# A change to a kernel

A Trainium2 kernel in raw Bass. Each change is traced through the code before it is run; then its result is given, and at the end why.

## The inputs

The reference program's inputs, by name, type and shape:

~~~text
x: float32 [4, 512, 512]
ctx_2048: float32 [4, 1024, 512]
g_xattn: float32 [1]
g_ffn: float32 [1]
L0_xattn_wq: float32 [512, 512]
L0_xattn_bq: float32 [512]
L0_xattn_wkv: float32 [1024, 512]
L0_xattn_bkv: float32 [1024]
L0_xattn_wp: float32 [512, 512]
L0_xattn_bp: float32 [512]
L0_ffn_gate_w: float32 [512, 1536]
L0_ffn_up_w: float32 [512, 1536]
L0_ffn_down_w: float32 [1536, 512]
L0_ffn_gate_scale: float32 [1536]
L0_ffn_up_scale: float32 [1536]
L0_ffn_down_scale: float32 [512]
~~~

## The kernel

This version passes the check below. Parts that the changes do not touch are left out, as marked.

~~~python
from contextlib import ExitStack
import numpy as np
import concourse.bass as bass
from concourse import mybir
ALU = mybir.AluOpType
ACT = mybir.ActivationFunctionType
AX = mybir.AxisListType
F32 = mybir.dt.float32
F16 = mybir.dt.float16
BF16 = mybir.dt.bfloat16
U16 = mybir.dt.uint16
P = 128
B, N, C = 4, 512, 512
M = 1024
H, DH = 16, 32
F = 1536
HG = P // DH
G = H // HG
CT, NT, MT, FT = C // P, N // P, M // P, F // P
SCALE = 1.0 / float(np.sqrt(DH))
EPS = 1e-5
ROUND = 1.5 * 2.0 ** 23
CMAX = 60000.0
FREE_RING, HEAD_RING = (0, 1, 2, 3), (0, 4, 5, 1, 2, 3)
O_BANK, DEN_BANK, PAIR = 4, 5, 6
DIFF, DIFF0 = 4, 2
# ... lines 27 to 36 stand in the diff
CHAIN_LAST = (["DEN"] + [f"O{t}" for t in range(NT)] + [f"OQT{c}" for c in range(CT)]
              + [f"PROJ{t}" for t in range(NT)] + [f"X2T{c}" for c in range(CT)])
CHAIN = (["V0"] + CHAIN_LAST[0:5] + ["V1", "V2", "V3"] + CHAIN_LAST[5:9] + ["V4"] + CHAIN_LAST[9:13]
         + ["V5", "V6", "V7"] + TURNED + CHAIN_LAST[13:])
PARTS = 2 * NT
# ... lines 42 to 49 stand in the diff
SINGLES = len(DIFFS) - _first
UNIT_MIDS0.update({SINGLES + 2: [("W", 0, 0)], SINGLES + 3: [("W", 1, 0)]})
UNIT_STEPS0[1] = UNIT_STEPS0[1] + [("K", 2, 0)]
UNIT_STEPS0[7] = UNIT_STEPS0[7] + [("K", 3, 0)]
UNIT_LIST0 = [s for u in range(G * MT) for s in UNIT_MIDS0.get(u, []) + UNIT_STEPS0[u]]
def slot(n):
    g, i = divmod(n, PARTS)
    turned = [("S", g - 1, 0)] if i == 1 and g else []
    halved = [("K", 0, 0)] if n == 0 else [("K", g + 1, 0)] if i == 1 and g < G - 1 else []
    before = [("R",) + DIFFS[n - 1][1:]] if n else []
    return turned + before + halved + DIFFS[n:n + 1] if n else halved + DIFFS[:1]
DOWN_AT = {"DOWN0": (2, 6, 10), "DOWN1": (2, 6, 10), "DOWN2": (2, 6), "DOWN3": (1, 8)}
DOWN_AT_LATE = {"DOWN0": (1, 4, 7, 10)}
def beside_products(gates, downs):
    places = [f"K{n}" for n in range(2, 8)] + [f"GU{k}" for k in gates] + [n for n in downs for _ in downs[n]]
    assert len(places) == len(DIFFS) + 2
    steps = {}
    for n, name in enumerate(places):
        steps.setdefault(name, []).append(slot(n) if n <= len(DIFFS) else [("S", G - 1, 0)])
    return steps
LATE = range(1, NT)
AHEAD = [beside_products([k for k in range(2 * FT) if k % 4 != 3], DOWN_AT)] * (B - 2)
AHEAD += [beside_products(range(2 * FT), DOWN_AT_LATE), {}]
GU_SEQ, DOWN_SEQ = [f"GU{i}" for i in range(2 * FT)], [f"DOWN{t}" for t in range(NT)]
def ffn_seq(b):
    seq = []
    for name in GU_SEQ + (DOWN_SEQ[:1] if b == B - 2 else DOWN_SEQ):
        tops = [f"TOP{s[1]}" for part in AHEAD[b].get(name, []) for s in part if s[0] == "S"]
# ... lines 78 to 88 left out
D_BANK = [{n: k % 8 if k < len(CHAIN) else FREE_RING[(k - len(CHAIN)) % 4] for k, n in enumerate(seq)}
          for seq in D_SEQ[:B - 1]]
_banks = (0, 1, 2, 3, 4, 5, 7, 0, 1, 2, 3, 4, 6, 5, 7, 0)
D_BANK.append({n: _banks[k] if k < len(_banks) else (k + 1) % 8 for k, n in enumerate(D_SEQ[B - 1])})
AHEAD_UNITS = ((11, 13, 15, 17, 19) + tuple(range(SINGLES, SINGLES + 8)), (3,) + tuple(range(8, 25)))
AHEAD_EARLY = (2, 2)
STREAM0 = [s for n in A_SEQ0 for part in STEPS0.get(n, []) for s in part] + UNIT_LIST0
assert [s for s in STREAM0 if s[0] == "D"] == DIFFS
STREAM0 = [s for s in STREAM0 if s[0] in "RSW"]
STREAM = [("R",) + s[1:] for s in DIFFS]
# ... lines 99 to 107 left out
assert _frees == B * len(DIFFS)
UNITS = G * MT
P_RING = (2, 3)
ADDED = (tuple(range(MT - 1)),) * G
ADD_HEADS = 2
ADD_PARTS = HG // ADD_HEADS
ADD_UNITS = [g * MT + t for g in range(G) for t in ADDED[g][1:]]
# ... lines 115 to 119 left out
W_STEPS = 3 * (C * F // P // WCH)
# ... lines 121 to 136 left out
X_COPIES = 1 + CT
# ... lines 138 to 141 left out
def a_count(name):
    return A_SEQ0.index(name) + 1
def by_act(name):
    return name[0] == "V"
def v_out_count(name):
    return int(name[1:]) + 1
def a_free_count(name):
    assert not by_act(name)
    return sum(n[0] not in "SX" and not by_act(n) for n in A_SEQ0[:A_SEQ0.index(name) + 1])
def hi_count(b, name):
    return b * len(HI_SEQ) + (HI_SEQ0 if b == 0 else HI_SEQ).index(name) + 1
def by_dve(name):
    return name[:2] not in ("OQ", "GU", "SX", "XT")
# ... lines 155 to 167 left out
def copies_count(b, name):
    return b * X_COPIES + TURNED.index(name) + 1
# ... lines 170 to 173 left out
def added(b, u):
    return b > 0 and u % MT in ADDED[u // MT]
def add_count(b, u, j):
    at = u + 1 if u % MT == 0 else u
# ... lines 178 to 188 left out
def diff_count(b, s):
    return b * len(DIFFS) + DIFFS.index(s) + 1
# ... lines 191 to 195 left out
def last_cols(half):
    return slice(half * C // LAST_PARTS, (half + 1) * C // LAST_PARTS)
# ... lines 198 to 206 left out
def build(nc, ctxT, x, wq, wkvT, wp, gate_w, up_w, down_w, bqT, bkT, bv, bp, gsT, usT, ds,
          g_x, g_f, out):
    with ExitStack() as ctx:
# ... lines 210 to 220 left out
        wkv_hi = sb("wkv_hi", [P, CT, 2 * C], F16)
        wkv_lo = sb("wkv_lo", [P, CT, 2 * C], F16)
        wqT = sb("wqT", [P, CT, C], BF16)
        wpT = sb("wpT", [P, CT, C], BF16)
        w_gate = sb("w_gate", [P, CT, F], F16)
        w_up = sb("w_up", [P, CT, F], F16)
        w_down = sb("w_down", [P, FT, C], F16)
        bv_bc = sb("bv_bc", [P, C])
        swp_bc = sb("swp_bc", [P, C])
        bp_bc = sb("bp_bc", [P, C])
        ds_bc = sb("ds_bc", [P, C])
# ... lines 232 to 245 left out
        ctx_hi = sb("ctx_hi", [P, CT, M], F16)
        ctx_lo = sb("ctx_lo", [P, CT, M], F16)
        kdiff = acc[:, 3, :].bitcast(F16).rearrange("p (s n) -> p s n", s=2)
        xres = sb("xres", [P, NT, C])
        x_last = wkv_lo[:, :, :].rearrange("p c n -> p (c n)").bitcast(F32).rearrange("p (t n) -> p t n", t=NT)
# ... lines 251 to 253 left out
        vv = sb("vv", [P, MT, C])
        kst = sb("kst", [P, 2, HG, M], F16)
        qst = sb("qst", [P, 2, HG, N], F16)
        xs = sb("xs", [P, NT, C])
        xq = sb("xq", [P, NT, C], BF16)
# ... lines 259 to 281 left out
        bv_rows = r1[0:DH + 1, 3, 0:C // 2].bitcast(F16)
        ones = r1[0:DH + 1, 3, C // 2:C // 2 + P // 2].bitcast(F16)
        sx_bc = r1[:, 0, :]
# ... lines 285 to 295 left out
        wst = w_up[:, :, :].rearrange("p c f -> p (c f)").bitcast(F32)[:, 0:CT * C].rearrange("p (t c) -> p t c", t=CT)
# ... lines 297 to 306 left out
        rows_ready, wv_low, xr_ready, x_copied = (
            sem("rows_ready"), sem("wv_low"), sem("xr_ready"), sem("x_copied"))
        pool_setup, dve_setup, act_setup, pe_setup, split_hi, pre_step = (
            sem("pool_setup"), sem("dve_setup"), sem("act_setup"), sem("pe_setup"), sem("split_hi"), sem("pre_step"))
        w_loaded = [sem("w_loaded0"), sem("w_loaded1"), sem("w_loaded2"), sem("w_loaded3")]
        rows_set = sem("rows_set")
        bv_set, v_out = sem("bv_set"), sem("v_out")
# ... lines 314 to 318 left out
        a_full, a_free, a_hi, qt_ready = sem("a_full"), sem("a_free"), sem("a_hi"), sem("qt_ready")
        dve_step, var_ready, rstd_ready = sem("dve_step"), sem("var_ready"), sem("rstd_ready")
        xq_ready, diag_ready, oy_ready, oq_ready, oqt_copied, x2_ready = (
            sem("xq_ready"), sem("diag_ready"), sem("oy_ready"), sem("oq_ready"), sem("oqt_copied"), sem("x2_ready"))
# ... lines 323 to 331 left out
        def bank(n, rows=P, dt=F32):
            v = ps[0:rows, n, :]
            return v if dt == F32 else v.bitcast(dt)
        def kept(b, n):
            return kept0[n % 2] if b == 0 else kept1[:, 2 * (n % 2):2 * (n % 2) + 2, :]
        def f2_at(b, part, i):
# ... lines 338 to 340 left out
            return (ctx_hi, ctx_lo, wkv_hi)[k][:, n // 2, n % 2 * N:(n % 2 + 1) * N]
        def gated(b, i):
            return (i, slice(0, N)) if b < B - 1 else (i % FT, slice(i // FT * HALF, (i // FT + 1) * HALF))
        def turned_half(c):
            return bank(A_BANK[f"XT{c}"], dt=BF16)[:, c % 2 * N:(c % 2 + 1) * N]
# ... lines 346 to 370 left out
        def _(sp):
            wkv_rows = wkvT.rearrange("(c p) o -> p c o", p=P)
            ctx_rows = ctxT[0].rearrange("(c p) m -> p c m", p=P)
            for k, chunks in enumerate(CHUNKS0):
                sp.dma_start(wkst[:, chunks, 0:C], wkv_rows[:, chunks, 0:C]).then_inc(wk_in[k], 16)
# ... lines 376 to 381 left out
            sp.dma_start(wkst[:, :, C:2 * C], wkv_rows[:, :, C:2 * C]).then_inc(wv_in, 16)
# ... lines 383 to 389 left out
            def load_weights(upto):
                for k in range(loads[0], upto):
                    if W_BEFORE[k] is not None:
# ... lines 393 to 401 left out
            def stack(dst_of, sources, g, upto=(0, 0, 0)):
                for dst4, src in enumerate(sources):
# ... lines 404 to 429 left out
            sp.wait_ge(a_free, a_free_count("K1"))
            stack(kst, (khi, khi, klo), 0)
            sp.wait_ge(a_free, a_free_count("Q0"))
            stack(qst, (qhi, qlo, qhi), 0)
            load_weights(W_AHEAD["keys1"])
            sp.wait_ge(a_free, a_free_count("K3"))
# ... lines 436 to 440 left out
            sp.wait_ge(a_free, a_free_count("Q1"))
# ... lines 442 to 444 left out
            for b in range(B):
                for g in range(2, G):
                    if b == 0:
                        load_weights(W_AHEAD[f"stack{g}"])
                    sp.wait_ge(s_full, exp_count(b, (g - 1) * MT - 1, HG - 1))
# ... lines 450 to 460 left out
                if b < B - 1:
                    sp.wait_ge(d_free, d_free_count(b, "Q0"))
# ... lines 463 to 491 left out
        def _(pool):
# ... lines 493 to 507 left out
            def split_ctx(b, c):
# ... lines 509 to 511 left out
                cols = slice(c * CTX_CHUNK, (c + 1) * CTX_CHUNK)
                nc.gpsimd.tensor_tensor(ctx_hi[:, :, cols], cf[:, :, :],
# ... lines 514 to 516 left out
                nc.gpsimd.tensor_tensor(ctx_lo[:, :, cols], cf[:, :, :], ctx_hi[:, :, cols],
                                        ALU.subtract).then_inc(ctx_ready, 1)
                pool.wait_ge(ctx_ready, n)
            def inverse_deviation(n, tiles=slice(0, NT)):
# ... lines 521 to 534 left out
            for c in range(CT):
                pool.wait_ge(split_hi, 3 * CT + c + 1)
                nc.gpsimd.tensor_tensor(wkv_lo[:, c, C:2 * C], wkst[:, c, C:2 * C], wkv_hi[:, c, C:2 * C],
                                        ALU.subtract).then_inc(wv_low, 1)
            pool.wait_ge(dve_setup, DVE_LOW)
            pool.wait_ge(split_hi, 3 * CT)
            nc.gpsimd.memset(ones[:, :], 1.0).then_inc(bv_set, 1)
            nc.gpsimd.memset(bv_rows[:, :], 0.0).then_inc(bv_set, 1)
            pool.wait_ge(consts_in, 5 * 16)
            for n, row in enumerate((0, DH)):
                pool.wait_ge(bv_set, 2 + n)
                nc.gpsimd.tensor_tensor(bv_rows[row:row + 1, :], bv_bc[row:row + 1, :],
                                        zero[row:row + 1, 0:1].broadcast_to([1, C]), ALU.add).then_inc(bv_set, 1)
            pool.wait_ge(bv_set, 4)
            nc.gpsimd.tensor_tensor(bv_rows[DH:DH + 1, :], bv_bc[DH:DH + 1, :], bv_rows[DH:DH + 1, :],
                                    ALU.subtract).then_inc(bv_set, 1)
            pool.wait_ge(bv_set, 5)
# ... lines 552 to 559 left out
            def first_units():
                for k in range(W_STEPS - W_LATE):
                    if k == W_EARLY:
                        pool.wait_ge(a_full, a_count(f"V{MT - 1}"))
# ... lines 564 to 577 left out
            for b in range(B):
# ... lines 579 to 587 left out
                else:
                    for h in range(2):
                        inverse_deviation(variance_of_x2(b) + h, slice(2 * h, 2 * h + 2))
# ... lines 591 to 609 left out
        def _(act):
            act.wait_ge(pool_setup, 3)
            nc.scalar.activation(table[:, :], zero[:, :], ACT.Tanh)
            for c in range(CT):
                act.wait_ge(wk_in[min(c, 2)], 16)
                nc.scalar.copy(wkv_hi[:, c, 0:C], wkst[:, c, 0:C]).then_inc(split_hi, 1)
                act.wait_ge(c0_in[min(c, 2)], 16)
                nc.scalar.copy(ctx_hi[:, c, 0:512], cst[:, c, 0:512]).then_inc(split_hi, 1)
            act.wait_ge(c0_in[len(CHUNKS0)], 16)
            for c in range(CT):
                nc.scalar.copy(ctx_hi[:, c, 512:1024], cst[:, c, 512:1024]).then_inc(split_hi, 1)
            def integer_rows(base, tiles=range(CT)):
                for t in tiles:
                    act.wait_ge(dve_setup, base + 6 + 2 * (t + 1))
                    nc.scalar.activation(wrows[:, t, :], wst[:, t, :], ACT.Copy, bias=-ROUND).then_inc(rows_ready, 1)
            def x_turned(full, count_of, bank_of):
                act.wait_ge(full, count_of("SX"))
                nc.scalar.copy(sx_bc, bank(bank_of("SX"))).then_inc(x_copied, 1)
                for c in range(CT):
                    act.wait_ge(full, count_of(f"XT{c}"))
                    nc.scalar.copy(xqT[:, c, :], bank(bank_of(f"XT{c}"), dt=BF16)[:, 0:N]).then_inc(x_copied, 1)
            def q_half(n, ct):
                act.wait_ge(qt_ready, n * CT + ct + 1)
                nc.scalar.activation(qhi[:, ct, :], qt[:, ct % 2, :], ACT.Identity,
                                     bias=bq_c[:, ct:ct + 1]).then_inc(a_hi, 1)
            def k_half(full, count, bank_no, n):
                ct, half = divmod(n, 2)
                act.wait_ge(full, count)
                nc.scalar.activation(khi[:, ct, half * 512:(half + 1) * 512], bank(bank_no),
                                     ACT.Identity, bias=bk_c[:, ct:ct + 1]).then_inc(a_hi, 1)
            def first_k_halves(names):
                for name in names:
                    k_half(a_full, a_count(name), A_BANK[name], int(name[1:]))
            act.wait_ge(biases_in, 2 * 16)
            first_k_halves(K_SEQ0[:6])
            act.wait_ge(dve_setup, DVE_WQ)
            for t in range(CT):
                nc.scalar.activation(wst[:, t, :], wst[:, t, :], ACT.Copy, bias=ROUND,
                                     scale=small[:, CT + t:CT + t + 1]).then_inc(wq_raised, 1)
            for t in range(CT):
                act.wait_ge(wq_raised, t + 1)
                nc.scalar.activation(wrows[:, t, :], wst[:, t, :], ACT.Copy, bias=-ROUND).then_inc(rows_ready, 1)
            act.wait_ge(wv_in, 16)
            for c in range(CT):
                nc.scalar.copy(wkv_hi[:, c, C:2 * C], wkst[:, c, C:2 * C]).then_inc(split_hi, 1)
            act.wait_ge(pe_setup, 1)
            for half in range(2):
                nc.scalar.copy(wqT[:, 2 * half:2 * half + 2, :], bank(6 + half, dt=BF16).rearrange(
                    "p (c n) -> p c n", c=2)).then_inc(wq_turned, 1)
            for t in range(NT):
# ... lines 660 to 670 stand in the diff
            def differences(b, steps):
                for s in steps:
                    if s[0] != "D":
                        continue
                    n, first_bank = DIFFS.index(s), diff_bank(b, s)
                    act.wait_ge(diff_full, diff_count(b, s))
                    if n >= 2:
                        act.wait_ge(m_free, FREE_AFTER[b, ("R",) + DIFFS[n - 2][1:]])
                    nc.scalar.activation(kept(b, n), ps[:, first_bank:first_bank + 2, :], ACT.Relu,
                                         scale=2.0).then_inc(diff_kept, 1)
            for c in range(CT):
                if c == CT - 1:
                    for part in STEPS0[f"Q{c}"]:
                        differences(0, part)
                q_half(0, c)
            for name in A_SEQ0[-MT:]:
                for part in STEPS0.get(name, []):
                    differences(0, part)
                if by_act(name):
                    act.wait_ge(a_full, a_count(name))
                    nc.scalar.copy(vv[:, int(name[1:]), :], bank(A_BANK[name])).then_inc(v_out, 1)
            def projection_weights(u):
                if u in WP_ROWS:
                    half = WP_ROWS.index(u)
                    integer_rows(DVE_WP, range(2 * half, 2 * half + 2))
                if ("W", 0, 0) in UNIT_MIDS0.get(u, []):
# ... lines 697 to 701 left out
                    for half in range(2):
                        nc.scalar.copy(wpT[:, 2 * half:2 * half + 2, :], bank(PAIR + half, dt=BF16).rearrange(
# ... lines 704 to 709 left out
            for b in range(B):
                nc.scalar.activation(table[:, :], zero[:, :], ACT.Exp)
                for u in range(UNITS):
                    g, t = divmod(u, MT)
# ... lines 714 to 726 left out
                    if t == 0 and g > 0:
                        act.wait_ge(o_full, b * G + g)
                        nc.scalar.copy(oT[:, g - 1, :], bank(O_BANK)).then_inc(o_out, 1)
# ... lines 730 to 732 left out
                nc.scalar.copy(denT, bank(DEN_BANK)).then_inc(den_out, 1)
                nc.scalar.copy(oT[:, G - 1, :], bank(O_BANK)).then_inc(o_out, 1)
                nc.scalar.activation(table[:, :], zero[:, :], ACT.Silu)
                if b < B - 1:
                    for t in range(NT):
                        act.wait_ge(xr_ready, (b + 1) * NT + t + 1)
                        nc.scalar.activation(xq[:, t, :], xs[:, t, :], ACT.Copy, bias=-ROUND).then_inc(xq_ready, 1)
                    act.wait_ge(ctx_ready, (b + 1) * CHUNKS)
                    for t in range(NT):
                        nc.scalar.activation(diag[:, t * P:(t + 1) * P], identf[:, :], ACT.Copy,
                                             scale=sx_in[:, t:t + 1]).then_inc(diag_ready, 1)
                def rounded_outputs(tiles):
                    for t in tiles:
                        act.wait_ge(oy_ready, b * NT + t + 1)
                        nc.scalar.activation(oq[:, t, :], onrm[:, t, :], ACT.Copy, bias=-ROUND).then_inc(oq_ready, 1)
                def x2_half(h):
                    cols = slice(h * HALF, (h + 1) * HALF)
                    for p in range(2):
                        name = f"X2H{h}{p}"
                        act.wait_ge(d_full, d_full_count(b, name))
                        nc.scalar.copy(x2T[:, 0, 2 * p:2 * p + 2, cols], bank(d_bank(b, name)).rearrange(
                            "p (c n) -> p c n", c=2)).then_inc(x2_hi, 1)
                if b < B - 1:
                    rounded_outputs(range(NT))
                    for c in range(CT):
                        act.wait_ge(d_full, d_full_count(b, f"OQT{c}"))
                        nc.scalar.copy(oqT[:, c, :], bank(d_bank(b, f"OQT{c}"), dt=BF16)[:, 0:N]).then_inc(oqt_copied, 1)
                    x_turned(d_full, lambda name: d_full_count(b, name), lambda name: d_bank(b, name))
                    for c in range(CT):
                        act.wait_ge(d_full, d_full_count(b, f"X2T{c}"))
                        nc.scalar.copy(x2T[:, 0, c, :], bank(d_bank(b, f"X2T{c}"))).then_inc(x2_hi, 1)
                else:
                    for h in range(2):
                        rounded_outputs(range(2 * h, 2 * h + 2))
                        act.wait_ge(d_full, d_full_count(b, f"OQH{h}"))
                        nc.scalar.copy(oqT[:, :, h * HALF:(h + 1) * HALF], bank(d_bank(b, f"OQH{h}"), dt=BF16).rearrange(
# ... lines 769 to 779 left out
                def f_split(i):
                    if i == 0 and b < B - 1:
                        act.wait_ge(d_free, d_free_count(b, f"Q{CT - 1}"))
                    tile, cols = gated(b, i)
                    act.wait_ge(fu_ready, b * FT + i + 1)
                    nc.scalar.copy(f2_at(b, 0, tile)[:, cols], fus[:, i % 2, 0:cols.stop - cols.start]).then_inc(f_hi, 1)
                for i in gates(b):
                    name = f"GU{2 * i}"
                    tile, cols = gated(b, i)
                    width = slice(0, cols.stop - cols.start)
# ... lines 790 to 804 left out
        def _(dve):
# ... lines 806 to 840 left out
            def raised(src, tiles, after):
                for t, n in zip(tiles, after):
# ... lines 843 to 860 left out
            def half_scales(tiles):
# ... lines 862 to 865 left out
                part = slice(tiles[0], tiles[-1] + 1)
# ... lines 867 to 869 left out
            def half_moments(src, tiles, after):
# ... lines 871 to 878 left out
                part = slice(tiles[0], tiles[-1] + 1)
                nc.vector.tensor_scalar(mv[:, part, 1], mv[:, part, 1], EPS, None, ALU.add).then_inc(var_ready, 1)
            def whole(parts):
                for _ in parts:
                    pass
            def scale_diagonals():
                for t in range(NT):
                    nc.vector.tensor_scalar(diag[:, t * P:(t + 1) * P], identf[:, :], sx_in[:, t:t + 1], None,
                                            ALU.mult).then_inc(diag_ready, 1)
            def x_ahead(n):
# ... lines 889 to 900 left out
                for part in halves:
                    ends.update(zip(part, scaled(xs, part)))
# ... lines 903 to 910 left out
            def k_low(b, n, bank_no, free):
                ct, half = divmod(n, 2)
                cols = slice(half * 512, (half + 1) * 512)
# ... lines 914 to 917 left out
            def q_scaled(n, src):
                nc.vector.scalar_tensor_tensor(
                    out=qt[:, n % 2, :], in0=src, scalar=sw_q[:, n:n + 1], in1=sx_bc,
                    op0=ALU.mult, op1=ALU.mult).then_inc(qt_ready, 1)
            def q_low(b, n, free):
                dve.wait_ge(a_hi, hi_count(b, f"Q{n}"))
                nc.vector.scalar_tensor_tensor(out=qlo[:, n, :], in0=qt[:, n % 2, :], scalar=bq_c[:, n:n + 1],
                                               in1=qhi[:, n, :], op0=ALU.add, op1=ALU.subtract).then_inc(free, 1)
# ... lines 926 to 929 left out
            def maxima(b, steps):
                for s in steps:
# ... lines 932 to 937 left out
                    if kind == "S" and b == 0:
# ... lines 939 to 942 left out
                    if kind == "S":
# ... lines 944 to 949 left out
                    dve.wait_ge(diff_kept, b * len(DIFFS) + n + 1)
# ... lines 951 to 956 left out
            def add_unit(b, u):
                if u not in ADD_UNITS:
                    return
                g = u // MT
                first = u % MT == ADDED[g][1]
# ... lines 962 to 969 left out
                    if first:
                        q = p_slot(b, u - 1, j)
                        other = prob[:, q:q + ADD_HEADS, :]
                    else:
                        other = sums
                        dve.wait_ge(p_dve, add_count(b, ADD_UNITS[ADD_UNITS.index(u) - 1], j))
                    nc.vector.tensor_tensor(sums, other, prob[:, p:p + ADD_HEADS, :], ALU.add).then_inc(p_dve, 1)
            def ctx_low(c, cols):
                chain(nc.vector.tensor_tensor(ctx_lo[:, c, cols], cst[:, c, cols], ctx_hi[:, c, cols],
                                              ALU.subtract), False)
            for c in range(CT):
                dve.wait_ge(split_hi, 2 * c + 1)
                chain(nc.vector.tensor_tensor(wkv_lo[:, c, 0:C], wkst[:, c, 0:C], wkv_hi[:, c, 0:C], ALU.subtract), False)
                dve.wait_ge(split_hi, 2 * c + 2)
                ctx_low(c, slice(0, 512))
            for c in range(CT):
                dve.wait_ge(split_hi, 2 * CT + c + 1)
                ctx_low(c, slice(512, 1024))
            dve.wait_ge(xs_in, 16)
            whole(moments(xs))
            def first_lows(names):
                for name in names:
                    k_low(0, int(name[1:]), A_BANK[name], a_free)
            dve.wait_ge(biases_in, 2 * 16)
# ... lines 994 to 1000 stand in the diff
            dve.wait_ge(xn_ready, NT)
            first_scales = scales(xs, sx_in)
            next(first_scales)
            dve.wait_ge(rows_ready, CT)
            nc.vector.tensor_scalar(wrows[:, :, :], wrows[:, :, :], 127.0, -127.0, ALU.min, ALU.max).then_inc(wq_clipped, 1)
            whole(first_scales)
            for ins in raised(xs, range(NT), scaled(xs, range(NT))):
# ... lines 1008 to 1014 stand in the diff
                for t in range(CT):
                    chain(nc.vector.tensor_scalar(wdiag[:, t * P:(t + 1) * P], identf[:, :], sw_p[:, t:t + 1], None,
                                                  ALU.mult), False)
                assert setup[0] == DVE_SETUP, setup[0]
            w_next = [0]
            def w_magnitudes():
                k = w_next[0]
                if k == W_STEPS:
                    return
                w_next[0] += 1
                w, mag = w_in[W_BUFFER[k]], w_mag[W_BUFFER[k]]
                dve.wait_ge(w_loaded[W_BUFFER[k]], 16 * W_COUNT[k])
                if W_BEFORE[k] is not None:
                    dve.wait_ge(w_done, W_BEFORE[k] + 1)
                nc.vector.tensor_scalar(mag.bitcast(U16), w.bitcast(U16).rearrange("p (n h) -> p n h", h=2)[:, :, 1],
                                        0x7F80, None, ALU.bitwise_and).then_inc(w_mask, 1)
                dve.wait_ge(w_mask, k + 1)
                nc.vector.tensor_scalar(mag, mag, 2.0 ** -6, 1.5 * 2.0 ** 20, ALU.max, ALU.mult).then_inc(w_magnitude, 1)
            def v_tile(full, count, bank_no, free, mt):
                dve.wait_ge(full, count)
                nc.vector.tensor_tensor(vv[:, mt, :], bank(bank_no), bv_bc[:, :], ALU.add).then_inc(free, 1)
            def down_tile(b, t, at, name):
                dve.wait_ge(d_full, d_full_count(at, name))
                if t >= 2:
                    dve.wait_ge(x_done, b * NT + t - 1)
                nc.vector.tensor_tensor(down[:, t % 2, :], bank(d_bank(at, name)), ds_bc[:, :],
                                        ALU.mult).then_inc(d_free, 1)
                dve.wait_ge(d_free, d_free_count(at, name))
# ... lines 1043 to 1049 stand in the diff
                dve.wait_ge(a_full, a_count(f"Q{n}"))
                q_scaled(n, bank(A_BANK[f"Q{n}"]))
                if n == 1:
                    first_lows(K_SEQ0[7:])
# ... lines 1054 to 1065 stand in the diff
                last = b == B - 1
                if b == 0:
                    ahead = x_ahead(1)
                for u in range(UNITS):
                    g, t = divmod(u, MT)
                    if b == 0:
                        maxima(0, UNIT_MIDS0.get(u, []))
                        maxima(0, UNIT_STEPS0[u])
                    if b == 0 and u in WP_UNITS:
                        next(wp_parts, None)
                    if not last and u in AHEAD_UNITS[b > 0]:
                        next(ahead, None)
                    if b > 0:
                        add_unit(b, u)
                    for _ in range(W_UNITS[u] if b == 0 else 0):
                        w_magnitudes()
                if not last:
                    assert next(ahead, "end") == "end"
                def next_v(*tiles):
                    for mt in tiles:
                        if not last:
                            v_tile(d_full, d_full_count(b, f"V{mt}"), d_bank(b, f"V{mt}"), d_free, mt)
                next_v(0)
                dve.wait_ge(d_full, d_full_count(b, "DEN"))
                for t in range(NT):
# ... lines 1091 to 1114 left out
                def x2_low(h):
                    cols = slice(h * HALF, (h + 1) * HALF)
# ... lines 1117 to 1121 left out
                def late_magnitudes(n):
                    for _ in range(n if b == 0 else 0):
                        w_magnitudes()
                if last:
# ... lines 1126 to 1177 left out
                if not last:
                    dve.wait_ge(x_copied, copies_count(b + 1, "SX"))
                    for n in range(CT):
                        name = f"Q{n}"
                        dve.wait_ge(d_full, d_full_count(b, name))
                        if n >= 2:
                            dve.wait_ge(d_free, d_free_count(b, f"Q{n - 2}"))
                        q_scaled(n, bank(d_bank(b, name)))
                        if n >= 1:
                            q_low(b + 1, n - 1, d_free)
                    q_low(b + 1, CT - 1, d_free)
# ... lines 1189 to 1192 left out
                for i in gates(b):
                    name = f"GU{2 * i + 1}"
                    tile, cols = gated(b, i)
                    width = slice(0, cols.stop - cols.start)
# ... lines 1197 to 1205 left out
                    if last and i == X2_BEHIND - 1:
# ... lines 1207 to 1210 left out
                for t in range(NT):
# ... lines 1212 to 1214 left out
                    for part in AHEAD[b].get(name, []):
                        if part == [("S", G - 1, 0)] and ahead:
                            for _ in range(AHEAD_EARLY[0]):
                                next(ahead)
                        maxima(b + 1, part)
                    if last and t == NT - 1:
                        continue
                    down_tile(b, t, b, name)
                if last:
                    dve.wait_ge(x_done, B * NT - 2)
                    for half in range(LAST_PARTS):
                        cols, at = last_cols(half), bank(d_bank(b, f"DOWN{NT - 1}") if half == 0 else LAST_BANK)
                        dve.wait_ge(d_full, d_full_count(b, f"DOWN{NT - 1}") + half)
                        nc.vector.tensor_tensor(down[:, 1, cols], at[:, cols], ds_bc[:, cols], ALU.mult).then_inc(d_free, 1)
                        dve.wait_ge(d_free, d_free_count(b, f"DOWN{NT - 1}") + half)
                        rows = residual(b, NT - 1)[:, cols]
                        nc.vector.tensor_tensor(rows, rows, down[:, 1, cols], ALU.add).then_inc(x_done, 1)
                for _ in range(AHEAD_EARLY[1] if ahead else 0):
                    next(ahead)
        @block.tensor
        def _(pe):
            def turn(out, blocks, last=None):
                for k, r in enumerate(blocks):
                    ident = identf if r.dtype == F32 else identb
                    mm = nc.tensor.transpose(out[:, k * P:(k + 1) * P], r, ident[:, :])
                if last is not None:
                    mm.then_inc(last, 1)
                return mm
            def turn_weights(first_bank):
                for c in range(CT):
                    out = bank(first_bank + c // 2, dt=BF16)[:, (c % 2) * C:(c % 2 + 1) * C]
                    mm = turn(out, [wrows[:, t, c * P:(c + 1) * P] for t in range(CT)])
# ... lines 1247 to 1253 stand in the diff
                        mm.then_inc(last, 1)
                    elif between and (k + 1) % every == 0:
                        between.pop(0)()
                assert not between
            def v_product(out, mt, last, between=(), bias=()):
                m = slice(mt * P, (mt + 1) * P)
# ... lines 1260 to 1265 stand in the diff
                terms = [t for k in range(CT) for t in (
                    (wkv_hi[:, k, o], ctx_hi[:, k, m]), (wkv_hi[:, k, o], ctx_lo[:, k, m]),
                    (wkv_lo[:, k, o], ctx_hi[:, k, m]))]
                pair(out, terms, full, between)
            def q_product(out, n, full):
                pair(out, [(wqT[:, k, n * P:(n + 1) * P], xqT[:, k, :]) for k in range(CT)], full)
            def scales_product(out, full):
                for t in range(NT):
                    mm = nc.tensor.matmul(out[:, t * P:(t + 1) * P], onesf[:, :],
                                          diag[:, t * P:(t + 1) * P], start=True, stop=True)
                mm.then_inc(full, 1)
            def turn_x(out_bank, n, full):
                turn(bank(out_bank, dt=BF16), [xq[:, t, n * P:(n + 1) * P] for t in range(NT)], full)
            def difference(b, s):
                _, g, i = s
                n, first_bank = DIFFS.index(s), diff_bank(b, s)
                if i == 0:
# ... lines 1283 to 1288 stand in the diff
                    pe.wait_ge(x_copied, copies_count(b, f"XT{CT - 1}"))
                    pe.wait_ge(d_free, d_free_count(b - 1, f"X2T{CT - 1}"))
                elif first_bank == diff_bank(b, DIFFS[n - 1]):
                    pe.wait_ge(diff_kept, diff_count(b, s) - 1)
                else:
                    pe.wait_ge(v_out, v_out_count(f"V{MT - 1}"))
                for k in range(2):
                    j = 2 * (i % 2) + k
                    rows = slice(j * DH, (j + 1) * DH)
                    mm = nc.tensor.matmul(bank(first_bank + k), qhi[rows, g, i // 2 * P:(i // 2 + 1) * P],
                                          kdiff[rows, g % 2, :], start=True, stop=True)
                mm.then_inc(diff_full, 1)
            def bank_free(b, name):
                before = d_before(b, name)
                if before is not None:
                    released(b, before)
            def released(b, before):
                if before[:2] == "GU":
                    pe.wait_ge(fu_ready, b * FT + int(before[2:]) // 2 + 1)
                elif before[:3] in ("OQT", "OQH"):
                    pe.wait_ge(oqt_copied, b * CT + int(before[3:]) + 1)
                elif before in TURNED:
                    pe.wait_ge(x_copied, copies_count(b + 1, before))
                else:
                    pe.wait_ge(d_free, d_free_count(b, before))
# ... lines 1314 to 1317 left out
            def maxima(b, s):
# ... lines 1319 to 1324 left out
                if kind == "S" and b > 0:
# ... lines 1326 to 1331 left out
                if before is None:
                    pe.wait_ge(a_free, a_free_count("Q1"))
                elif before[1][0] == "S":
# ... lines 1335 to 1350 left out
                if kind == "S":
# ... lines 1352 to 1354 left out
                for k in range(2):
                    j = 2 * (i % 2) + k
                    rows = slice(j * DH, (j + 1) * DH)
# ... lines 1358 to 1360 left out
            def scores(b, u, j):
                g, t = divmod(u, MT)
# ... lines 1363 to 1366 left out
                if single(b, u):
                    if u == 0 and j < 2:
                        pe.wait_ge(v_out, max(v_out_count(n) for n in A_BANK if by_act(n) and A_BANK[n] == first_bank))
# ... lines 1370 to 1373 left out
                elif b == 0 and first_bank == DIFF0:
                    pe.wait_ge(diff_kept, len(DIFFS))
# ... lines 1376 to 1386 left out
            def values(b, u):
                g, t = divmod(u, MT)
                if u == 0 and b == 0:
                    pe.wait_ge(v_out, v_out_count(f"V{MT - 1}"))
                    pe.wait_ge(m_free, FREE_AFTER[0, ("R",) + DIFFS[_first - 1][1:]])
                if u == 0:
                    pe.wait_ge(diff_kept, sum(diff_bank(b, s) == DIFF for s in DIFFS) + b * len(DIFFS))
# ... lines 1394 to 1396 left out
                for j in range(HG):
                    h = g * HG + j
                    mm = nc.tensor.matmul(ps[j * DH:(j + 1) * DH, O_BANK, :],
                                          vv[:, t, h * DH:(h + 1) * DH], prob[:, p_slot(b, u, j), :],
                                          start=(t == 0), stop=(t == MT - 1))
                if added(b, u):
                    mm.then_inc(p_used, 1)
                elif t == MT - 1:
                    mm.then_inc(o_full, 1)
            def sums(b, u):
                if added(b, u):
                    return
                g = u // MT
                for j in range(HG):
                    mm = nc.tensor.matmul(ps[j * DH:(j + 1) * DH, DEN_BANK, :], esel[:, g, :],
                                          prob[:, p_slot(b, u, j), :], start=(u == (MT - 1 if b else 0)), stop=(u == UNITS - 1))
                mm.then_inc(p_used, 1)
            def down_step(b, out, t, i, cols=slice(0, C)):
# ... lines 1415 to 1418 left out
            def totals(b, g):
                pe.wait_ge(p_dve, add_count(b, g * MT + ADDED[g][-1], HG - 1))
# ... lines 1421 to 1424 left out
                    mm.then_inc(acc_read, 1)
            def a_wait(name):
                same = [n for n in A_SEQ0[:A_SEQ0.index(name)] if A_BANK[n] == A_BANK[name]]
                if same and same[-1] in TURNED:
                    pe.wait_ge(x_copied, copies_count(0, same[-1]))
                elif same and by_act(same[-1]):
                    pe.wait_ge(v_out, v_out_count(same[-1]))
                elif same:
                    pe.wait_ge(a_free, a_free_count(same[-1]))
            for c in range(CT):
                pe.wait_ge(split_hi, 2 * c + 2)
                for part, (wk, ctx_part) in enumerate(((wkv_hi, ctx_hi), (wkv_lo, ctx_hi), (wkv_hi, ctx_lo))):
                    if part > 0:
                        pe.wait_ge(dve_setup, 2 * c + part)
                    for name in K_SEQ0[:CT]:
                        o = slice(int(name[1:]) // 2 * P, (int(name[1:]) // 2 + 1) * P)
                        first, final = c == 0 and part == 0, c == CT - 1 and part == 2
                        mm = nc.tensor.matmul(bank(A_BANK[name]), wk[:, c, o], ctx_part[:, c, 0:512],
                                              start=first, stop=final)
                        if final:
                            mm.then_inc(a_full, 1)
            for k, name in enumerate(K_SEQ0):
                if k < CT:
                    continue
                if k == CT:
# ... lines 1450 to 1458 stand in the diff
                if by_act(name):
                    pe.wait_ge(bv_set, 5)
# ... lines 1461 to 1482 stand in the diff
            for b in range(B):
                last = b == B - 1
                for u in range(UNITS):
                    g, t = divmod(u, MT)
                    scores(b, u, 0)
                    scores(b, u, 1 if single(b, u) else 2)
                    if u >= 1:
                        values(b, u - 1)
                    if single(b, u):
                        scores(b, u, 2)
                        scores(b, u, 3)
                    for s in UNIT_MIDS0.get(u, []) if b == 0 else []:
                        maxima(b, s)
                    if u >= 1:
                        sums(b, u - 1)
                    for s in UNIT_STEPS0[u] if b == 0 else []:
                        maxima(b, s)
                    if b > 0 and t == 0 and g > 0:
                        totals(b, g - 1)
                values(b, UNITS - 1)
                if b > 0:
                    totals(b, G - 1)
                sums(b, UNITS - 1)
                for name in d_seq(b):
# ... lines 1507 to 1515 left out
                    if last and kind == "DOWN" and n == NT - 1:
# ... lines 1517 to 1534 left out
                    elif kind == "V":
# ... lines 1536 to 1549 left out
                    elif kind == "PROJ":
                        if n == 0 and not last:
                            pe.wait_ge(oqt_copied, (b + 1) * CT)
                        elif last:
                            pe.wait_ge(oqt_copied, b * CT + n // 2 + 1)
                        pair(out, [(oqT[:, k, n * P:(n + 1) * P], wpT[:, k, :]) for k in range(CT)], d_full)
                    elif kind == "SX":
                        pe.wait_ge(diag_ready, (b + 2) * NT)
                        scales_product(out, d_full)
# ... lines 1559 to 1566 left out
                    elif kind == "Q":
                        if n == 0:
                            pe.wait_ge(x_copied, (b + 2) * X_COPIES)
# ... lines 1570 to 1572 left out
                    elif kind == "GU":
                        i, k = divmod(n, 2)
                        i, cols = gated(b, i)
                        if n == 0 and not last:
                            pe.wait_ge(d_free, d_free_count(b, f"X2T{CT - 1}"))
                        elif last and n % (2 * FT) == 0:
# ... lines 1579 to 1586 left out
                    elif last and n == NT - 1:
# ... lines 1588 to 1591 left out
                    else:
                        for i in range(FT):
# ... lines 1594 to 1599 left out
                            elif n == 2 and last:
# ... lines 1601 to 1603 left out
def kernel(**inputs):
# ... lines 1605 to 1608 left out
    laid = {
# ... lines 1610 to 1618 left out
        "bkT": cols(a["L0_xattn_bkv"][:C]),
        "bv": a["L0_xattn_bkv"][C:],
# ... lines 1621 to 1633 left out
    out = nc.dram_tensor("out", (B, N, C), F32, kind="ExternalOutput").ap()
# ... lines 1635 to 1637 left out
~~~

## The check

Each version is built for the chip and then run in the instruction-level simulator with its race detector on. The run must end, and the outputs must be finite and agree with the reference within bounds. A version can fail by a data race, a semaphore race, a deadlock, NaN or inf, wrong values, a read of memory that it has not written, or a refusal by the build. The simulator fills memory that was never written with NaN and refuses most reads of bytes that still belong to an earlier tile. The race detector takes semaphore waits and drains, with what follows from them, as order. Queue order serves between TensorE's matmuls and transposes, except in the row-tile case below; on another engine it does not order a compute instruction's write after an earlier compute instruction's read, whatever the distance. It also counts as data races, when nothing orders them, two engines on one PSUM bank and 32-partition quadrant, reads included; two matmuls from different row tiles of one tiling mode into one bank and quadrant; and two Pool instructions in which different Q7 cores both read or both write the same 16 partitions, the cores being counted from each operand's start partition. A wait on an engine's compute instruction covers its earlier compute instructions. Most reads of SBUF or PSUM bytes last written under another tensor's name are refused, padding included.

## Change 1, to the kernel above

~~~diff
--- before.py
+++ after.py
@@ -27,10 +27,11 @@
 SCORES = ((0, 2), (0, 6, 2))
 K_SEQ0 = [f"K{n}" for n in (0, 2, 4, 6, 1, 3, 5, 7)]
 TURNED = ["SX"] + [f"XT{c}" for c in range(CT)]
-A_SEQ0 = K_SEQ0 + TURNED + [f"Q{c}" for c in range(CT)] + [f"V{m}" for m in range(MT)]
-A_BANK = {n: HEAD_RING[k % 6] for k, n in enumerate(K_SEQ0)}
-A_BANK.update(SX=5, XT0=6, XT1=6, XT2=7, XT3=7, Q0=6, Q1=7, Q2=1, Q3=2)
-A_BANK.update({f"V{m}": FREE_RING[(m - 1) % 4] for m in range(MT)})
+TURNED0 = TURNED[1:] + TURNED[:1]
+A_SEQ0 = K_SEQ0 + TURNED0 + [f"Q{c}" for c in range(CT)] + [f"V{m}" for m in range(MT)]
+A_BANK = dict(zip(K_SEQ0, (0, 4, 1, 2, 5, 3, 0, 4)), SX=5, XT0=6, XT1=6, XT2=7, XT3=7, Q0=6, Q1=7, Q2=0, Q3=3,
+              V0=1, V1=2, V2=0, V3=3, V4=1, V5=2, V6=0, V7=3)
+BEGUN = 2
 CHUNKS0 = (slice(0, 1), slice(1, 2), slice(2, CT))
 HI_SEQ = [f"Q{c}" for c in range(CT)] + [f"K{n}" for n in range(8)]
 HI_SEQ0 = [n for n in A_SEQ0 if n[0] in "QK"]
@@ -42,8 +43,8 @@
 DIFFS = [("D", g, i) for g in range(G) for i in range(PARTS)]
 def rest(n):
     return [("R",) + DIFFS[n][1:]] + DIFFS[n + 1:n + 2]
-STEPS0 = {"Q3": [DIFFS[:1]], "V0": [rest(0)], "V1": [rest(1), rest(2)], "V2": [rest(3)], "V3": [rest(4), rest(5)],
-          "V4": [rest(6)], "V5": [rest(7)], "V6": [[("S", 0, 0)], rest(8)], "V7": [rest(9), []]}
+STEPS0 = {"Q3": [DIFFS[:1]], "V2": [rest(0), rest(1)], "V3": [rest(2), rest(3)], "V4": [rest(4), rest(5)],
+          "V5": [rest(6), rest(7)], "V6": [[("S", 0, 0)], rest(8)], "V7": [rest(9), []]}
 _first = 10
 UNIT_STEPS0 = {u: rest(_first + u) if _first + u < len(DIFFS) else [] for u in range(G * MT)}
 UNIT_MIDS0 = {PARTS * g - _first: [("S", g - 1, 0)] for g in range(2, G + 1)}
@@ -660,11 +661,11 @@
                 act.wait_ge(xr_ready, t + 1)
                 nc.scalar.activation(xq[:, t, :], xs[:, t, :], ACT.Copy, bias=-ROUND).then_inc(xq_ready, 1)
             first_k_halves(K_SEQ0[6:7])
-            act.wait_ge(a_full, a_count("SX"))
-            nc.scalar.copy(sx_bc, bank(A_BANK["SX"])).then_inc(x_copied, 1)
             for c in range(CT):
                 act.wait_ge(a_full, a_count(f"XT{c | 1}"))
                 nc.scalar.copy(xqT[:, c, :], turned_half(c)).then_inc(x_copied, 1)
+            act.wait_ge(a_full, a_count("SX"))
+            nc.scalar.copy(sx_bc, bank(A_BANK["SX"])).then_inc(x_copied, 1)
             first_k_halves(K_SEQ0[7:8])
             act.wait_ge(gates_in, 2 * 16)
             nc.scalar.activation(tg_c[:, :], g_c[:, :], ACT.Tanh).then_inc(act_setup, 1)
@@ -994,7 +995,7 @@
             dve.wait_ge(wq_in, 16)
             whole(weight_scales(sw_q))
             assert setup[0] == DVE_WQ, setup[0]
-            first_lows(K_SEQ0[:2])
+            first_lows(K_SEQ0[:4])
             dve.wait_ge(rstd_ready, 1)
             for ins in normalised(xs, xs):
                 ins.then_inc(xn_ready, 1)
@@ -1008,7 +1009,7 @@
                 ins.then_inc(xr_ready, 1)
             dve.wait_ge(pool_setup, 7)
             scale_diagonals()
-            first_lows(K_SEQ0[2:7])
+            first_lows(K_SEQ0[4:7])
             def projection_weights():
                 dve.wait_ge(wp_in, 16)
                 yield from quantise_weight(sw_p)
@@ -1043,7 +1044,7 @@
                 nc.vector.tensor_tensor(residual(b, t), residual(b, t), down[:, t % 2, :], ALU.add).then_inc(x_done, 1)
             wp_parts = projection_weights()
             key_difference(0, 0)
-            dve.wait_ge(x_copied, 1)
+            dve.wait_ge(x_copied, X_COPIES)
             for n in range(CT):
                 if n >= 2:
                     dve.wait_ge(a_free, a_free_count(f"Q{n - 2}"))
@@ -1054,12 +1055,12 @@
                 if 1 <= n < CT - 1:
                     q_low(0, n - 1, a_free)
             for n in range(MT):
-                if n == 3:
+                if n == BEGUN + 1:
                     key_difference(0, 1)
                 for k, part in enumerate(STEPS0.get(f"V{n}", [])):
                     maxima(0, part)
-                    if n < 2 and k == 0:
-                        q_low(0, CT - 2 + n, a_free)
+                    if n == BEGUN:
+                        q_low(0, CT - 2 + k, a_free)
                 if n >= MT - W_EARLY:
                     w_magnitudes()
             for b in range(B):
@@ -1247,7 +1248,7 @@
                 mm.then_inc(pe_setup, 1)
             def pair(out, terms, last, between=(), behind=False):
                 between = list(between)
-                every = len(terms) // (max(len(between), 2) if between and behind else len(between) + 1)
+                every = len(terms) // (len(between) + (0 if between and behind else 1))
                 for k, (l, r) in enumerate(terms):
                     mm = nc.tensor.matmul(out, l, r, start=(k == 0), stop=(k == len(terms) - 1))
                     if k == len(terms) - 1:
@@ -1260,6 +1261,17 @@
                 pair(out, [t for k in range(CT) for t in (
                     (ctx_hi[:, k, m], wkv_hi[:, k, C:2 * C]), (ctx_lo[:, k, m], wkv_hi[:, k, C:2 * C]),
                     (ctx_hi[:, k, m], wkv_lo[:, k, C:2 * C]))] + list(bias), last, between, True)
+            def begin_v(out, mt):
+                m = slice(mt * P, (mt + 1) * P)
+                for k in range(CT):
+                    for part in (ctx_hi, ctx_lo):
+                        nc.tensor.matmul(out, part[:, k, m], wkv_hi[:, k, C:2 * C],
+                                         start=(k == 0 and part is ctx_hi), stop=False)
+            def end_v(out, mt, last, bias):
+                m = slice(mt * P, (mt + 1) * P)
+                for k in range(CT):
+                    nc.tensor.matmul(out, ctx_hi[:, k, m], wkv_lo[:, k, C:2 * C], start=False, stop=False)
+                nc.tensor.matmul(out, bias[0], bias[1], start=False, stop=True).then_inc(last, 1)
             def k_product(out, n, full, between=()):
                 ct, half = divmod(n, 2)
                 o, m = slice(ct * P, (ct + 1) * P), slice(half * 512, (half + 1) * 512)
@@ -1283,6 +1295,7 @@
                     pe.wait_ge(a_hi, hi_count(b, f"Q{g}"))
                     pe.wait_ge(kdiff_ready, b * G + g + 1)
                 if n == 0 and b == 0:
+                    pe.wait_ge(x_copied, X_COPIES)
                     pe.wait_ge(a_free, max(a_free_count(name) for name in A_BANK if name[0] in "KVQ"
                                            and not by_act(name) and A_BANK[name] in (DIFF, DIFF + 1)))
                 elif n == 0:
@@ -1450,9 +1463,15 @@
                     pe.wait_ge(dve_setup, 3 * CT)
                 a_wait(name)
                 k_product(bank(A_BANK[name]), int(name[1:]), a_full)
+            for _ in range(CT * 3):
+                nc.tensor.matmul(bank(6), wkv_hi[:, 0, 0:P], ctx_hi[:, 0, 0:512], start=True, stop=True)
             pe.wait_ge(pool_setup, 7)
             pe.wait_ge(wq_clipped, 1)
             turn_weights(6)
+            pe.wait_ge(split_hi, 4 * CT)
+            for n in range(BEGUN):
+                a_wait(f"V{n}")
+                begin_v(bank(A_BANK[f"V{n}"]), n)
             def first_v(n):
                 name = f"V{n}"
                 a_wait(name)
@@ -1461,22 +1480,26 @@
                 v_product(bank(A_BANK[name]), n, a_full, [lambda part=part: [maxima(0, s) for s in part]
                                                           for part in STEPS0.get(name, [])],
                           [(ones[:, :], bv_rows[:, :])] if by_act(name) else ())
-            pe.wait_ge(diag_ready, NT)
-            a_wait("SX")
-            scales_product(bank(A_BANK["SX"]), a_full)
             pe.wait_ge(xq_ready, NT)
             for n in range(CT):
                 pe.wait_ge(wq_turned, n // 2 + 1)
                 turn(turned_half(n), [xq[:, t, n * P:(n + 1) * P] for t in range(NT)], a_full)
-            pe.wait_ge(x_copied, X_COPIES)
+            pe.wait_ge(diag_ready, NT)
+            a_wait("SX")
+            scales_product(bank(A_BANK["SX"]), a_full)
+            pe.wait_ge(x_copied, CT)
             for n in range(CT):
-                a_wait(f"Q{n}")
+                if n >= 2:
+                    a_wait(f"Q{n}")
                 q_product(bank(A_BANK[f"Q{n}"]), n, a_full)
-            pe.wait_ge(wv_low, CT)
             for part in STEPS0[f"Q{CT - 1}"]:
                 for s in part:
                     maxima(0, s)
-            for n in range(MT):
+            pe.wait_ge(wv_low, CT)
+            pe.wait_ge(bv_set, 5)
+            for n in range(BEGUN):
+                end_v(bank(A_BANK[f"V{n}"]), n, a_full, (ones[:, :], bv_rows[:, :]))
+            for n in range(BEGUN, MT):
                 first_v(n)
             pe.wait_ge(rows_set, 1 + G)
             pe.wait_ge(minus_in, 16)
~~~

### Trace

1. The diff in order.
 - Head tables: `TURNED0` puts XT0..XT3 before SX in `A_SEQ0`. `A_BANK` becomes K0=0, K2=4, K4=1, K6=2, K1=5, K3=3, K5=0, K7=4, SX=5, XT=6,6,7,7, Q0=6, Q1=7, Q2=0, Q3=3, V0..V7=1,2,0,3,1,2,0,3. `BEGUN = 2`.
 - `STEPS0`: V0 and V1 lose their steps, and V2 gets `[rest(0), rest(1)]`.
 - ACT: the SX copy moves behind the four XT copies (`x_copied`).
 - DVE: key lows split 4/3/1 (`a_free`). The wait before the Q loop becomes `X_COPIES`. `key_difference(0, 1)` stays at n=3. `q_low` for Q2 and Q3 moves to n=2.
 - PE: `pair` spacing, `begin_v`/`end_v`, an added `x_copied` wait in `difference`, 12 matmuls into bank 6, and the new order of V, XT, SX, Q.

2. `a_full` counts. PE increments now come as K (8), XT0..XT3 (9 to 12), SX (13), Q0..Q3 (14 to 17), V0 (18) and onward. `begin_v` has no `then_inc`; `end_v` increments at its last matmul. This matches `A_SEQ0.index(name) + 1`. ACT waits for XT1 at 10, XT3 at 12 and SX at 13, so the counts agree.

3. The 12 extra matmuls write bank 6 with fp16 operands, `wkv_hi[:, 0, 0:P]` and `ctx_hi[:, 0, 0:512]`, both already used by K products. The next writer of bank 6 is `turn_weights(6)` on the same engine, over the full array. The Trainium skill's PSUM page states that matmuls start and complete in program order. ACT reads bank 6 only after `pe_setup`. Nothing collides.

4. Does the partial sum of V0 in bank 1 survive until `end_v`? `a_wait("V0")` finds K4, so it waits for `a_free` at 3; `a_wait("V1")` finds K6 and waits for 4. Between begin and end PE writes banks 6, 7 (XT), 5 (SX), 6, 7, 0, 3 (Q0..Q3) and D0. `difference` at n=0 waits for the banks `(DIFF, DIFF + 1)` = 4, 5. Banks 1 and 2 are untouched, so no `start=True` clears them. `begin_v` waits `split_hi` at 16, which covers the V columns of `wkv_hi`; `ctx_lo` is covered by `dve_setup` at `3 * CT`. Sound.

5. `x_copied` order at b=0 is XT0..XT3 = 1..4, SX = 5, while `copies_count(0, ...)` still follows `TURNED`. Is the old numbering used? Q0 and Q1 skip `a_wait`; `x_copied` at `CT` = 4 covers all four XT copies out of banks 6 and 7. DVE waits for 5 before it reads `sx_bc`. D0's bank 5 (SX) is covered by the added wait for 5. No stale count reaches an access.

6. `a_free` before the V loop. `a_free_count` numbers K0, K2, K4, K6, K1, K3, K5, K7 as 1..8 and Q0..Q3 as 9..12. On DVE, `first_lows` gives 4, then 3, then K7 in the Q loop at n=1: 8. In the same loop `if 1 <= n < CT - 1: q_low(0, n - 1, a_free)` runs at n=1 (Q0: 9) and n=2 (Q1: 10). The loop's own waits are `Q0` at n=2 (9) and `Q1` at n=3 (10), both met. PE's Q2 waits for K5 in bank 0 (7) and Q3 for K3 in bank 3 (6). After the Q loop `a_free` stands at 10.

7. PE in the V loop. The STEPS0 entry for Q3 issues D0; `end_v` for V0 and V1 follows with no steps between. Then `first_v(2)` runs `a_wait("V2")`. The names in bank 0 ahead of V2 are K0, K5 and Q2, so `same[-1]` is Q2 and PE executes `pe.wait_ge(a_free, 11)`. Only after that wait comes `v_product`, whose `between` list holds the two parts of V2. With 12 + 1 terms and two parts, `every` is 13 // 2 = 6, so R0 and D1 are issued after matmul 6, R1 and D2 after matmul 12.

8. DVE in the same region. At n=0 and n=1 `STEPS0.get` returns nothing, so no `q_low` runs. At n=2, k=0 the code runs `maxima(0, part)` with part = [R0, D1], and only then `q_low(0, CT - 2 + k, a_free)` with k=0, the eleventh increment. Can another line give increment 11? Every K low has been counted, Q0 and Q1 are done, and `q_scaled` increments only `qt_ready`. None of the printed `a_free` increments is left.

9. Does DVE's R0 need PE's R0? PE's `maxima` for R waits on `a_free_count("Q1")` when there is no earlier user (Q0 and Q1 held banks 6 and 7, the pair), and then runs a two-matmul loop over `rows`. Later users wait for the previous user to be freed. So R is a PE product into PSUM. DVE's `maxima` for R waits on `diff_kept`; its remaining lines are left out. A DVE step that consumes a PSUM product needs a wait that orders it after the matmul, directly or through another engine, and the version that passes must hold one under the race detector. The consumer being DVE is inferred from the release scheme and the matching step lists, not from a printed read.

10. The loop by hand: PE stops at `a_free` ≥ 11 before V2. R0 sits behind that wait in PE's stream. DVE stops in `maxima(0, [R0, D1])` on PE's R0. `q_low` of Q2, which would bring `a_free` to 11, sits behind that on DVE's stream. ACT can finish D0's Relu, because D0 was issued after Q3, and `q_half` for all four Q halves, but it increments no `a_free`. Pool and SP print no `a_free` increment either.

11. Did the earlier version hold the same cycle? There V0 was in bank 3, V1 in bank 0, V2 in bank 1 and V3 in bank 2, with Q2=1 and Q3=2. R0 lay inside V0 and Q2's low came just after it, while the wait for Q2 came only at V2, and for Q3 at V3. R0 preceded the wait for 11 on PE. The change moves R0 behind that wait and keeps R0 ahead of the eleventh increment on DVE, so the cycle is new.

12. Remaining places: `values` and single `scores` take their `v_out` bounds from `A_BANK`, so they follow the new banks. `end_v` has its `wv_low` and `bv_set` waits ahead of it. Nothing there fails earlier.

13. Forecast: the outstanding fault is the wait cycle PE (V2 waits for Q2's low) – DVE (Q2's low waits behind R0) – PE (R0 inside V2). It depends on fixed queue order, so it is met on every schedule before any output is stored. Its only unprinted link is DVE's wait for the R product. A hang is the expected result.

Verdict before the run: it deadlocks (chance of passing: 7 in 100).

### Result

The version deadlocked.

~~~text
DeadlockException: Deadlock detected!
simulate(): machine quiescent with 18 timeline(s) still parked — deadlock:
  core 0 I-106: parked on SemWait { wait: SyncWait { sync_type: semaphore, id: 136, ant_name: Some("w_done"), wait_mode: sem_ge_imm, wait_value: Some(1), wait_reg: None }, receive_overhead_ns: 0 }
  core 0 I-1229: parked on SemWait { wait: SyncWait { sync_type: semaphore, id: 168, ant_name: Some("diff_full"), wait_mode: sem_ge_imm, wait_value: Some(2), wait_reg: None }, receive_overhead_ns: 8 }
  core 0 I-3195: parked on SemWait { wait: SyncWait { sync_type: semaphore, id: 164, ant_name: Some("m_full"), wait_mode: sem_ge_imm, wait_value: Some(1), wait_reg: None }, receive_overhead_ns: 11 }
  core 0 I-5553: parked on SemWait { wait: SyncWait { sync_type: semaphore, id: 150, ant_name: Some("a_free"), wait_mode: sem_ge_imm, wait_value: Some(11), wait_reg: None }, receive_overhead_ns: 12 }
  core 0 I-678: parked on SemWait { wait: SyncWait { sync_type: semaphore, id: 135, ant_name: Some("w_magnitude"), wait_mode: sem_ge_imm, wait_value: Some(1), wait_reg: None }, receive_overhead_ns: 35 }
[cut]
~~~

## Trying a fix

Steps 7 to 10 found it. PE is parked on `a_free` 11 before V2; `m_full` 1 fits DVE's R0, ahead of Q2's low, and `diff_full` 2 fits ACT's D1. Each `q_low` has to precede its `maxima` on DVE; that keeps the new banks and steps.

~~~diff
--- before.py
+++ after.py
@@ -1059,7 +1059,7 @@
                     key_difference(0, 1)
                 for k, part in enumerate(STEPS0.get(f"V{n}", [])):
-                    maxima(0, part)
                     if n == BEGUN:
                         q_low(0, CT - 2 + k, a_free)
+                    maxima(0, part)
                 if n >= MT - W_EARLY:
                     w_magnitudes()
~~~

Q2's low needs only `q_half` of Q2, which ACT runs before D0, so `a_free` reaches 11 without R0. Q3's low needs ACT past D0, already issued, and supplies 12 for V3. Counts and their order stay the same. The remaining risk is a race or bank conflict later that the hang hid, in left-out lines such as the first scores beside the moved V banks; the printed waits make that less likely than a pass. Chance of passing: 82 in 100.

The patched version passed the check.

The run confirms that with Q2's low ahead of R0 the wait at 11 is met and the program ends; the patched version was not run on a chip. The cause says "Each `q_low` has to precede its `maxima`": only Q2's must, since V3's wait for Q3's low stands after all of V2. The second reorder merely puts R1 behind Q3's low. Tying `m_full` to R0 rests on left-out lines. V2's entry in `A_BANK` is another place to mend.

## Why change 1 failed

A count that gates a product must be reachable without any step issued behind that gate. `a_wait` derives the gate from the last earlier name in the bank, so `A_SEQ0` and the bank table decide it, and `STEPS0` decides which steps stand behind it. Before the change R0 stood in V0, ahead of that gate.

A chip would hang too (not run). The code fixes the cycle, and the Trainium skill says matmuls start in program order and VectorE's queue is strict FIFO.

The trace in hindsight. The cause is the one forecast. Steps 7, 8 and 10 decided it, and their counts recompute correctly (10 before V2, `every` = 6).

Step 12 is false where it says "`values` and single `scores` take their `v_out` bounds from `A_BANK`". Of the two, the printed bound in `scores` uses `A_BANK`; `values` waits on `v_out_count(f"V{MT - 1}")`, which is 8 whatever the banks. The outcome does not rest on it.

Step 9 inferred VectorE's wait for R's product from left-out lines. The parked wait on `m_full` supports it, and so does the patched version, which passes with only the order of `q_low` and `maxima` changed on VectorE.

To carry over. When a change reassigns PSUM banks and also moves steps interleaved with a product, recompute which release each product now waits for, and check that no step issued behind that wait is needed before that release on the releasing engine.
